# A change to a kernel

A Trainium2 kernel in raw Bass. Each change is traced through the code before it is run; then its result is given, and at the end why.

## The inputs

From the reference program:

~~~python
kernel_name = 'mk_prb_d2_jaxref_r8_cc65b2'
~~~

The reference program's inputs, by name, type and shape:

~~~text
L0_attn_x: float32 [16, 512, 128]
L0_attn_Wq: float32 [128, 128]
L0_attn_Wk: float32 [128, 128]
L0_attn_Wv: float32 [128, 128]
L0_attn_Wo: float32 [128, 128]
L0_attn_biases: float32 [16, 65]
L0_attn_tau: float32 [16]
L0_ffn_w_gate: float32 [352, 128]
L0_ffn_w_up: float32 [352, 128]
L0_ffn_w_down: float32 [128, 352]
L1_attn_w_qkv: float32 [128, 384]
L1_attn_w_out: float32 [128, 128]
L1_ffn_gate_w: float32 [4, 128]
L1_ffn_eg: float32 [4, 344, 128]
L1_ffn_eu: float32 [4, 344, 128]
L1_ffn_ed: float32 [4, 128, 344]
L1_ffn_sg: float32 [344, 128]
L1_ffn_su: float32 [344, 128]
L1_ffn_sd: float32 [128, 344]
~~~

## The kernel

This version passes the check below. Parts that the changes do not touch are left out, as marked.

~~~python
from contextlib import ExitStack
import numpy as np
import concourse.bass as bass
from concourse import mybir
from concourse.alu_op_type import AluOpType as ALU
ACT = mybir.ActivationFunctionType
AX_X = mybir.AxisListType.X
F32 = mybir.dt.float32
F16 = mybir.dt.float16
I32 = mybir.dt.int32
P = 128
L = 512
T = L // P
D = 128
H = 16
HD = D // H
R = 32
HG = P // R
G = H // HG
WINDOW = 64
MASKED = -1.0e30
NO_MIN = 3.0e38
NV = HD + 1
VW = H * NV + R - NV
I0 = 352
I1 = 344
E = 4
NE = E + 1
# ... lines 29 to 31 left out
BX = T * D // FP4
NT = I0 // FP4
BH = T * I0 // FP4
BW = (6 * D + I0) // FP4
HALF_STEP = 1.5 * 2.0 ** 22
EPS = 1e-5
SC = float(HD) ** -0.25
NQKV1 = 3 * D + E
STEPS = [(g, i) for g in range(G) for i in range(T)]
NS = len(STEPS)
SLOTS = NS * HG
BLOCKS_TO = [sum(i + 1 for _, i in STEPS[:n]) for n in range(NS + 1)]
NBLK = BLOCKS_TO[NS]
RING_AT = [0, 512, 1536, 3072]
NPB = 4
NLIN = 6
ATT = SLOTS
# ... lines 49 to 51 left out
HID_AMAX, HID_STEP, HID_SCALED = (18, 19, 34, 35), 36, (38, 39, 40, 41)
HID_MAGIC, HID_ADD, HID_SUB, HID_MUL = (48, 50, 52, 54), (56, 58, 60, 62), (57, 59, 61, 63), (64, 66, 68, 70)
TURN_H, FUTURE_V, FUTURE_Y = (ATT + 11, ATT + 13, ATT + 13, ATT + 15), ATT + 61, ATT + 63
WO, WO_LAST, ADD_X1 = (L1 + 7, L1 + 8, L1 + 9, L1 + 11), L1 + 12, L1 + 13
TURN_X1, QKV1 = L1 + 19, L1 + 20
ROPE1 = (1, 1, 3, 3)
KV, TURN_Q32 = (L1 + 29, L1 + 29, L1 + 31), L1 + 30
LIN = [L1 + (35, 37, 39, 41, 43, 45, 49, 51)[v // 2] for v in range(H)]
INTRA = (L1 + 40, L1 + 42, L1 + 46, L1 + 53)
TOT, TURN_O1 = (L1 + 55, L1 + 57, L1 + 59, L1 + 61), L1 + 63
ROUTER = L1 + 31
GATE1 = [L1 + p for p in (25, 28, 31, 33, 35, 38, 40, 42, 44, 47, 49, 52, 54, 57, 60)]
DOWN1 = [GATE1[3 * e + 2] + 4 for e in range(NE - 1)] + [L1 + 65]
STORE_Y = L1 + 70
TURN_STACK0, TURN_STACK1 = (33, ATT + 1), QKV1 + 8
TURNS = (("x", (TURN_X,)), ("xq", (TURN_XQ,)), ("hid", TURN_H), ("xn1", (TURN_X1,)),
         ("q32", (TURN_Q32,)), ("intra", INTRA), ("o1", (TURN_O1,)))
EXTRAS = (("fx", (FUTURE_X,)), ("fv", (FUTURE_V,)), ("fy", (FUTURE_Y,)), ("kv", KV), ("lin", LIN), ("tot", TOT))
def at(table, p):
    return [(name, k) for name, places in table for k, place in enumerate(places) if place == p]
class Signal:
    def __init__(self, sem, per):
        self.sem, self.per = sem, per
    def at(self, b, k):
        return b * self.per + k
class Schedule:
    def __init__(self, nb):
        self.nb = nb
        self.turn, self.score, self.g_ps, self.g_taken = {}, {}, {}, {}
        self.units, taken = [], [0, 0]
        def gate_ticket(key, k):
            self.g_ps[key], self.g_taken[key] = len(self.g_ps), taken[k]
            taken[k] += 1
        for f, s in self.slots():
# ... lines 86 to 88 left out
            for b, p in self.beside(f, s):
                if p in INTRA and p % 2 == 0:
                    self.turn["intra", b, INTRA.index(p)] = len(self.turn)
            for blk in self.blocks(f, s):
                self.turn[("probs",) + blk] = len(self.turn)
            for b, p in self.beside(f, s):
# ... lines 95 to 102 left out
                for layer, places in enumerate((GATE0, GATE1)):
                    if p in places:
                        self.units.append((layer, b, places.index(p)))
                        gate_ticket(("gate", layer, b, places.index(p)), 0)
                    if p - 1 in places:
                        gate_ticket(("up", layer, b, places.index(p - 1)), 1)
        self.unit = {key: n for n, key in enumerate(self.units)}
    def has(self, b):
        return 0 <= b < self.nb
    def slots(self):
        for f in range(-1, self.nb + 2):
            for s in range(SLOTS if f <= self.nb else 8):
                yield f, s
    def beside(self, f, s):
        return [(b, SLOTS * (f - b + 1) + s) for b in range(f - 2, f + 2) if self.has(b)]
    def blocks(self, f, s):
        b, m = divmod(NS * f + s // HG - 2, NS)
        if s % 2 or not self.has(b):
            return []
        return [(b, m, k) for k in (s % HG, s % HG + 1) if k <= STEPS[m][1]]
    def blocks_before(self, f, s):
        if s % HG:
            return []
        return [blk for back in (4, 2) for blk in self.blocks(*divmod(SLOTS * f + s - back, SLOTS))]
def build(nc, x, wq, wk, wv, wo, wo_pad, bias, tau, tau_col_in, wg, wu, wd, wqkv1, wout1, eg, eu, ed,
          cos, sin, ident, tri, inv_row, inv_col, head_mask, head_of, suffix, sel, lower, out):
    NB = x.shape[0]
    plan = Schedule(NB)
    has = plan.has
    with ExitStack() as ctx:
        def sb(name, shape, dt=F32):
            return ctx.enter_context(nc.sbuf_tensor(name, shape, dt))
        def signal(name, per=1):
            return Signal(ctx.enter_context(nc.semaphore(name)), per)
        identf = sb("identf", [P, P])
        ident16 = sb("ident16", [P, P], F16)
        cos_t = sb("cos_t", [P, T, HD])
        sin_t = sb("sin_t", [P, T, HD])
        tri_t = sb("tri_t", [P, P])
        suffix_t = sb("suffix_t", [P, T, T - 1])
        head_of_t = sb("head_of_t", [P, H])
        inv_col_t = sb("inv_col_t", [P, T])
        lower_t = sb("lower_t", [P, E, E])
        head_mask_t = sb("head_mask_t", [P, H, NV])
        sel_t = sb("sel_t", [P, HG * NV])
        bias_t = sb("bias_t", [P, 1 + H, 256])
        tau_t = sb("tau_t", [P, H])
        tau_col = sb("tau_col", [P, 1])
        tau_row = sb("tau_row", [P, T, H])
        tau_future = sb("tau_future", [P, L])
        minus_half = sb("minus_half", [P, T])
        eps_t = sb("eps_t", [P, T])
        wqkv0_t = sb("wqkv0_t", [P, 3 * D])
        wo_t = sb("wo_t", [P, D])
        wo_pad_t = sb("wo_pad_t", [P, G, D])
        wgq = sb("wgq", [P, 384])
        wuq = sb("wuq", [P, 384])
        wdq = sb("wdq", [P, 3, D])
        wqkv1_t = sb("wqkv1_t", [P, NQKV1])
        wout1_t = sb("wout1_t", [P, D])
        eg_t = sb("eg_t", [P, NE, I1])
        eu_t = sb("eu_t", [P, NE, I1])
        ed_t = sb("ed_t", [P, NE, 3, D])
        x_t = sb("x_t", [P, T, D])
        x1 = sb("x1", [P, T, D])
        stats = sb("stats", [P, 2, T, 6])
        moments = sb("moments", [P, 2, T, 2])
        rstd = sb("rstd", [P, 2, T])
        shift = sb("shift", [P, 2, T])
        xn = sb("xn", [P, T, D])
# ... lines 173 to 185 left out
        kx = [sb(f"kx{k}", [P, T, H, R], F16) for k in range(2)]
        vx0 = sb("vx0", [P, 2, T, VW])
        vx1 = sb("vx1", [P, T, VW])
        qkT0 = sb("qkT0", [P, G, 2, L], F16)
        qkT1 = sb("qkT1", [P, G, 2, L], F16)
        x_future = sb("x_future", [P, 2, T - 1])
        v_future = sb("v_future", [P, T - 1, H])
        y_future = sb("y_future", [P, T - 1, D])
        hid = sb("hid", [P, T * I0])
        hqT = sb("hqT", [P, T, 3, P])
        ring = sb("ring", [P, 5120])
        neg_max = sb("neg_max", [P, 2, HG])
        row_sum = sb("row_sum", [P, 2, HG])
        row_rcp = sb("row_rcp", [P, 2, HG])
        pb = sb("pb", [P, NPB, HG * P])
        o_stack = sb("o_stack", [P, G, L])
        lin = sb("lin", [P, NLIN, T, P])
        nd = sb("nd", [P, G, L])
        elu_m = sb("elu_m", [P, 3, 2 * D])
        qT32 = sb("qT32", [P, L])
        oT = qT32
        den = sb("den", [P, 2, H])
        state = sb("state", [P, T - 1, H * NV])
        state_d = sb("state_d", [P, H * NV])
        gl = sb("gl", [P, T, E])
        gmax = sb("gmax", [P, T])
        gs = sb("gs", [P, 4, T, E])
        gsum = sb("gsum", [P, 2, T])
        gcmp = sb("gcmp", [P, 2, T, E, E])
        comb = sb("comb", [P, T, E])
        tanh_t = sb("tanh_t", [P, 2, L])
        h1 = sb("h1", [P, 2, 3, L])
        ps = ctx.enter_context(nc.psum_tensor("ps", [P, 8, 512], F32))
        def bank(k):
            return ps[:, k, :]
        def bank16(k):
            return ps[:, k, :].bitcast(F16)
        def score_bank(q):
            return q % 2
        def turn_bank(q):
            return 2 + q % 2
        PV, G0, G1, Y = 4, 5, 6, 7
        WEIGHT_BANKS = (PV, Y, 1)
        s_first = signal("first_constants_loaded")
# ... lines 230 to 240 left out
        y_out = signal("y_stored", 16)
        two = lambda name, per=1: [signal(f"{name}_{k}", per) for k in range(2)]
        stats_ok = two("stats_ready", T)
        mom_ok = two("moments_ready", T)
        var_ok = two("variance_ready")
        rstd_ok = two("rstd_ready")
        shift_ok = two("norm_shift_ready")
        xn_ok = two("xn_ready", T)
        x_step_ok = signal("x_fp4_step_ready", 3)
        x_scaled = signal("x_fp4_scaled")
# ... lines 251 to 258 left out
        h_fp4 = signal("hidden_fp4_ready", T)
        prod_ok = two("rope_products", T)
        qk_ok = two("rope_ready", T)
        hi_ok = two("stack_high", 2 * T)
        lo_ok = two("stack_low", 2 * T)
        st0_ok = two("stack0_turned", 16 * 2 * T)
        st1_ok = signal("stack1_turned", 16 * 2 * T)
        glog_ok = signal("router_logits_stored", T)
        elum_ok = signal("elu_negative_part", T)
        elue_ok = signal("elu_exp", T)
        elu_ok = signal("elu_ready", T)
        s_ps = signal("scores_in_psum")
        s_taken = signal("scores_taken")
        t_ps = signal("turned_in_psum")
        t_taken = two("turned_taken")
        g_ps = signal("gates_in_psum")
        g_taken = two("gates_taken")
        y_ps = signal("output_in_psum", 1 + NE)
        y_taken = signal("output_taken", 1 + NE)
        pv_ps = signal("pv_in_psum", NBLK)
        os_ok = signal("o_stack_ready", G)
        exp_ok = signal("exp_with_sum", NS * HG)
        rcp_ok = signal("row_rcp_ready", NS)
        p_ok = signal("probs_scaled", NS * HG)
        tanh_ok = signal("tanh_ready")
        kvd_ok = signal("state_masked", T - 2)
        st_ok = signal("state_ready", T - 2)
        den_ok = signal("denominator_ready", T)
        dr_ok = signal("denominator_rcp", T)
        r_ok = signal("router_step", 16)
        rexp_ok = signal("router_exp")
        acc_ok = signal("accumulated", E * T)
        first = [(identf[:, :], ident), (wqkv0_t[:, 0:D], wq), (wqkv0_t[:, D:2 * D], wk), (wqkv0_t[:, 2 * D:], wv),
                 (cos_t[:, :, :], cos), (sin_t[:, :, :], sin), (suffix_t[:, :, :], suffix)]
        fp4_weights = []
        for k, w in enumerate((wg, wu)):
            for c, (r0, n) in enumerate(CH0):
                fp4_weights.append((hid[0:n, (3 * k + c) * D:(3 * k + c + 1) * D], w[r0:r0 + n, :]))
        fp4_weights.append((hid[:, 6 * D:6 * D + I0], wd))
        inv_row_t = ring[:, 0:L]
        consts = [
            (inv_row_t, inv_row), (inv_col_t[:, :], inv_col), (head_of_t[:, :], head_of),
            (tau_t[:, :], bass.AP(tau.tensor, 0, [[0, P], [1, H]])), (tau_col[:, :], tau_col_in),
        ]
        consts_late = [(bias_t[:, 1:1 + H, 64:256], bias), (wo_t[:, :], wo), (wo_pad_t[:, :, :], wo_pad)]
        consts_layer1 = [
            (wqkv1_t[:, :], wqkv1), (tri_t[:, :], tri), (head_mask_t[:, :, :], head_mask), (lower_t[:, :, :], lower),
            (sel_t[:, :], sel.rearrange("p r c -> p (r c)")),
            (wout1_t[:, :], wout1), (eg_t[:, :, :], eg), (eu_t[:, :, :], eu),
        ]
        for c, (r0, n) in enumerate(CH1):
            consts_layer1.append((ed_t[0:n, :, c, :], ed[:, r0:r0 + n, :].rearrange("e i d -> i e d")))
        N_FIRST, N_WLOAD, N_CONST, N_LATE, N_L1 = (16 * len(v) for v in (first, fp4_weights, consts, consts_late, consts_layer1))
        def ring_of(i, r):
            w = (i + 1) * P
            return ring[:, RING_AT[i] + r * w:RING_AT[i] + (r + 1) * w]
        def block_index(b, m, k):
            return NBLK * b + BLOCKS_TO[m] + k
        def gate_out(layer, u):
            if layer == 0:
                return P, I0, hid[:, u * I0:(u + 1) * I0]
            e, c = divmod(u, 3)
            return CH1[c][1], L, h1[0:CH1[c][1], e % 2, c, :]
        def gate_out_free(eng, layer, b, u):
            if layer == 0:
                if has(b - 1):
                    eng.wait_ge(t_ps.sem, plan.turn["hid", b - 1, u] + 1)
            else:
                e, c = divmod(u, 3)
                if c == 0 and (b or e >= 2):
                    eng.wait_ge(y_ps.sem, y_ps.at(b, e) if e >= 2 else y_ps.at(b - 1, 5 + e))
        def gate_stored(layer, b, u):
            return plan.g_taken["gate", layer, b, u] + 1
        def blocks(ap):
            return ap.rearrange("p (n k) -> p n k", k=FP4)
        block = ctx.enter_context(nc.Block())
        @block.sync
        def _(sp):
            def load(b):
                sp.dma_start(x_t[:, :, :], x[bass.ds(b, 1)].rearrange("b (t p) d -> p (b t) d", p=P)).then_inc(x_in.sem, 16)
            def load_residual(b):
                sp.dma_start(x1[:, :, :], x[bass.ds(b, 1)].rearrange("b (t p) d -> p (b t) d", p=P)).then_inc(x1_in.sem, 16)
            def store(b):
                sp.wait_ge(y_taken.sem, y_taken.at(b, 1 + NE))
                sp.dma_start(out[bass.ds(b, 1)].rearrange("b (t p) d -> p (b t) d", p=P), x1[:, :, :]).then_inc(y_out.sem, 16)
            def turn_stack0(b, half):
                sp.wait_ge(lo_ok[0].sem, lo_ok[0].at(b, 2 * T))
                if has(b - 1):
                    sp.wait_ge(s_ps.sem, plan.score["score", b - 1, (half + 1) * SLOTS // 2 - 1] + 1)
                groups = slice(half * G // 2, (half + 1) * G // 2)
                heads = slice(half * H // 2, (half + 1) * H // 2)
                for t in range(T):
                    for a, v in enumerate((qx[0], kx[0])):
                        sp.dma_start_transpose(qkT0[:, groups, a, t * P:(t + 1) * P],
                                               v[:, t, heads, :].rearrange("p h r -> p (h r)")).then_inc(st0_ok[half].sem, 16)
            def turn_stack1(b, t):
                sp.wait_ge(lo_ok[1].sem, lo_ok[1].at(b, 2 * t + 2))
                if t == 0 and has(b - 1):
                    sp.wait_ge(s_ps.sem, plan.score["lin", b - 1, H - 1] + 1)
                for a, v in enumerate((qx[1], kx[1])):
                    sp.dma_start_transpose(qkT1[:, :, a, t * P:(t + 1) * P],
                                           v[:, t, :, :].rearrange("p h r -> p (h r)")).then_inc(st1_ok.sem, 16)
            load(0)
            for dst, src in first:
                sp.dma_start(dst, src).then_inc(s_first.sem, 16)
            for dst, src in fp4_weights:
                sp.dma_start(dst, src).then_inc(s_wload.sem, 16)
            for dst, src in consts:
                sp.dma_start(dst, src).then_inc(s_const.sem, 16)
            for dst, src in consts_late:
                sp.dma_start(dst, src).then_inc(s_late.sem, 16)
            for dst, src in consts_layer1:
                sp.dma_start(dst, src).then_inc(s_l1.sem, 16)
            load_residual(0)
            for f, s in plan.slots():
                for b, p in plan.beside(f, s):
                    if p == 3 and has(b + 1):
                        sp.wait_ge(xn_ok[0].sem, xn_ok[0].at(b, T))
                        load(b + 1)
                    if p in TURN_STACK0:
                        turn_stack0(b, TURN_STACK0.index(p))
                    if 0 <= p - TURN_STACK1 < T:
                        turn_stack1(b, p - TURN_STACK1)
                    if p == STORE_Y:
                        store(b)
                    if p == STORE_Y + 1 and has(b + 1):
                        sp.wait_ge(y_out.sem, y_out.at(b, 16))
                        load_residual(b + 1)
            sp.wait_ge(y_out.sem, y_out.at(NB - 1, 16))
        @block.vector
        def _(dve):
            def fp4_steps(src, buf, n, done, b):
                amax, step, rcp = (buf[:, k, 0:n] for k in (0, 1, 0))
                dve.tensor_reduce(amax, blocks(src), AX_X, ALU.max, apply_absolute_value=True).then_inc(done.sem, 1)
                dve.wait_ge(done.sem, done.at(b, 1))
                dve.tensor_scalar(step, amax, 1.0 / 6.0, 1e-12, ALU.mult, ALU.max).then_inc(done.sem, 1)
                dve.wait_ge(done.sem, done.at(b, 2))
                dve.reciprocal(rcp, step).then_inc(done.sem, 1)
            def fp4_magic(m, a, done, b, k=0):
                dve.tensor_scalar(m.bitcast(I32), a.bitcast(I32), 0x7F800000, None, ALU.bitwise_and).then_inc(done.sem, 1)
                dve.wait_ge(done.sem, done.at(b, k + 1))
                dve.tensor_scalar(m, m, 1.0, HALF_STEP, ALU.max, ALU.mult).then_inc(done.sem, 1)
# ... lines 401 to 408 left out
            for k in range(2):
                ones = vx0[:, k, :, 0:H * NV].rearrange("p t (h c) -> p t h c", c=NV)[:, :, :, HD]
                dve.memset(ones, 1.0)
            dve.memset(bias_t[:, 0, :], 0.0).then_inc(s_set.sem, 1)
            W, WM = hid[:, 0:BW * FP4], ring[:, L:L + BW * FP4]
            def weights(s):
# ... lines 415 to 434 left out
                if s == 19:
                    dve.wait_ge(s_const.sem, N_CONST)
                    dve.memset(y_future[:, :, :], 0.0)
                    dve.memset(bias_t[:, 1:1 + H, 0:64], 0.0)
                    dve.tensor_scalar(tau_future[:, :], inv_row_t, tau_col[:, 0:1], 0.0, ALU.mult, ALU.max)
                    dve.tensor_tensor(tau_row[:, :, :], inv_col_t[:, :].unsqueeze(2).broadcast_to([P, T, H]),
                                      tau_t[:, :].unsqueeze(1).broadcast_to([P, T, H]), ALU.mult).then_inc(s_set.sem, 1)
            def norm_stats(b, layer, src):
                for t in range(T):
                    dve.bn_stats(stats[:, layer, t, :], src[:, t, :]).then_inc(stats_ok[layer].sem, 1)
                for t in range(T):
                    dve.wait_ge(stats_ok[layer].sem, stats_ok[layer].at(b, t + 1))
                    dve.nop(nofuse=True)
                    dve.bn_aggr(moments[:, layer, t, :], stats[:, layer, t, :]).then_inc(mom_ok[layer].sem, 1)
            def norm_shift(b, layer):
                dve.wait_ge(rstd_ok[layer].sem, rstd_ok[layer].at(b, 1))
                dve.scalar_tensor_tensor(out=shift[:, layer, :], in0=moments[:, layer, :, 0], scalar=-1.0, in1=rstd[:, layer, :],
                                         op0=ALU.mult, op1=ALU.mult).then_inc(shift_ok[layer].sem, 1)
# ... lines 453 to 470 left out
            def biased(b, s):
# ... lines 472 to 475 left out
                dve.wait_ge(s_ps.sem, q + 1)
                if r == 0 and NS * b + n >= T:
                    bb, m = divmod(NS * b + n - T, NS)
                    dve.wait_ge(t_ps.sem, plan.turn["probs", bb, m, i] + 1)
                src, dst = bank(score_bank(q))[:, 0:w * P], ring_of(i, r)
                if w <= 2:
                    add = bias_t[:, 1 + h, 256 - w * P:256]
                else:
                    half = w * P // 2
                    src = src.rearrange("p (a n) -> p a n", a=2)
                    dst = dst.rearrange("p (a n) -> p a n", a=2)
                    add = bias_t[:, 0:h + 2:h + 1, 256 - half:256]
                dve.tensor_tensor_reduce(out=dst, in0=src, in1=add, scale=-1.0, scalar=NO_MIN, op0=ALU.add, op1=ALU.min,
                                         accum_out=neg_max[:, n % 2, r:r + 1]).then_inc(s_taken.sem, 1)
            def row_rcp_of(b, m):
                dve.wait_ge(exp_ok.sem, exp_ok.at(b, HG * (m + 1)))
                if NS * b + m >= 2:
                    dve.wait_ge(p_ok.sem, HG * (NS * b + m - 1))
                dve.reciprocal(row_rcp[:, m % 2, :], row_sum[:, m % 2, :]).then_inc(rcp_ok.sem, 1)
            def from_scores(b, name, k):
# ... lines 496 to 503 left out
                elif name == "fy":
                    dve.tensor_copy(y_future[0:H, :, :], src[0:H, 0:(T - 1) * D].rearrange("p (i d) -> p i d", d=D)).then_inc(s_taken.sem, 1)
                elif name == "kv":
                    if k >= 2:
# ... lines 508 to 526 left out
            def silu(layer, b, u):
                rows, n, v = gate_out(layer, u)
                k = plan.unit[layer, b, u]
                dve.wait_ge(tanh_ok.sem, k + 1)
                gate_out_free(dve, layer, b, u)
                dve.scalar_tensor_tensor(out=v, in0=tanh_t[0:rows, k % 2, 0:n], scalar=1.0, in1=bank(G0)[0:rows, 0:n],
                                         op0=ALU.add, op1=ALU.mult).then_inc(g_taken[0].sem, 1)
            def hidden(layer, b, u):
                rows, n, v = gate_out(layer, u)
                dve.wait_ge(g_ps.sem, plan.g_ps["up", layer, b, u] + 1)
                dve.wait_ge(g_taken[0].sem, gate_stored(layer, b, u))
                dve.scalar_tensor_tensor(out=v, in0=v, scalar=0.5, in1=bank(G1)[0:rows, 0:n],
                                         op0=ALU.mult, op1=ALU.mult).then_inc(g_taken[1].sem, 1)
            def elu_low(b, t):
                dve.wait_ge(qk_ok[1].sem, qk_ok[1].at(b, t + 1))
                if t >= 3:
                    dve.wait_ge(elu_ok.sem, elu_ok.at(b, t - 2))
                dve.tensor_scalar(elu_m[:, t % 3, :], qk[:, t, :], 0.0, None, ALU.min).then_inc(elum_ok.sem, 1)
            def elu_high(b, t):
                dve.wait_ge(elue_ok.sem, elue_ok.at(b, t + 1))
                dve.scalar_tensor_tensor(out=qk[:, t, :], in0=qk[:, t, :], scalar=0.0, in1=elu_m[:, t % 3, :],
                                         op0=ALU.max, op1=ALU.add).then_inc(elu_ok.sem, 1)
# ... lines 549 to 590 left out
            def accumulate(b, e):
                dve.wait_ge(y_ps.sem, y_ps.at(b, e + 2))
                y = bank(Y).rearrange("p (t d) -> p t d", t=T)
                if e < E:
# ... lines 595 to 606 left out
            def hidden_amax(b, t):
                dve.wait_ge(g_taken[1].sem, plan.g_taken["up", 0, b, t] + 1)
                dve.tensor_reduce(q_step[:, 0, t * NT:(t + 1) * NT], blocks(hid[:, t * I0:(t + 1) * I0]), AX_X, ALU.max,
                                  apply_absolute_value=True).then_inc(h_amax_ok.sem, 1)
            def hidden_step(b):
                dve.wait_ge(h_amax_ok.sem, h_amax_ok.at(b, T))
                dve.tensor_scalar(q_step[:, 1, :], q_step[:, 0, :], 1.0 / 6.0, 1e-12, ALU.mult, ALU.max).then_inc(h_step_ok.sem, 1)
                dve.wait_ge(h_step_ok.sem, h_step_ok.at(b, 1))
                dve.reciprocal(q_step[:, 0, :], q_step[:, 1, :]).then_inc(h_step_ok.sem, 1)
            def hidden_magic(b, t):
                tile = slice(t * I0, (t + 1) * I0)
                dve.wait_ge(h_scaled.sem, h_scaled.at(b, t + 1))
                fp4_magic(q_m[:, tile], hid[:, tile], h_magic, b, 2 * t)
            def products(b, p):
                for layer, places in enumerate((GATE0, GATE1)):
                    if p - 1 in places:
                        silu(layer, b, places.index(p - 1))
                    if p - 2 in places:
                        hidden(layer, b, places.index(p - 2))
            def urgent(b, p):
# ... lines 627 to 630 left out
                if p == ADD_X1:
                    dve.wait_ge(y_ps.sem, y_ps.at(b, 1))
                    dve.wait_ge(x1_in.sem, x1_in.at(b, 16))
                    dve.tensor_tensor(x1[:, :, :], x1[:, :, :], bank(Y).rearrange("p (t d) -> p t d", t=T),
# ... lines 635 to 694 left out
        def _(pool):
# ... lines 696 to 700 left out
            def by_block(v, n):
                return v.unsqueeze(2).broadcast_to([P, n, FP4])
            def times_block(dst, src, v, n, done):
                pool.tensor_tensor(blocks(dst), blocks(src), by_block(v, n), ALU.mult).then_inc(done.sem, 1)
            def rstd_of(b, layer):
                pool.wait_ge(mom_ok[layer].sem, mom_ok[layer].at(b, T))
                pool.tensor_tensor(rstd[:, layer, :], moments[:, layer, :, 1], eps_t[:, :], ALU.add).then_inc(var_ok[layer].sem, 1)
                pool.wait_ge(var_ok[layer].sem, var_ok[layer].at(b, 1))
                pool.tensor_tensor(rstd[:, layer, :], rstd[:, layer, :], minus_half[:, :], ALU.pow).then_inc(rstd_ok[layer].sem, 1)
            def rope_add(b, layer, t):
                pool.wait_ge(prod_ok[layer].sem, prod_ok[layer].at(b, t + 1))
                pool.tensor_tensor(qk[:, t, :], prod[:, t % 2, 0, :], prod[:, t % 2, 1, :], ALU.add).then_inc(qk_ok[layer].sem, 1)
            def stack_low(b, layer, t):
                pool.wait_ge(hi_ok[layer].sem, hi_ok[layer].at(b, 2 * t + 2))
                q = qk[:, t, 0:D].rearrange("p (h x) -> p h x", x=HD)
                kk = qk[:, t, D:2 * D].rearrange("p (h x) -> p h x", x=HD)
                pool.tensor_tensor(qx[layer][:, t, :, 16:24], q, qx[layer][:, t, :, 0:8], ALU.subtract).then_inc(lo_ok[layer].sem, 1)
                pool.tensor_tensor(kx[layer][:, t, :, 8:16], kk, kx[layer][:, t, :, 0:8], ALU.subtract).then_inc(lo_ok[layer].sem, 1)
            def scale_probs(b, m, r):
                g, i = STEPS[m]
                pool.wait_ge(rcp_ok.sem, rcp_ok.at(b, m + 1))
                e = ring_of(i, r)
                pool.tensor_scalar(e, e, row_rcp[:, m % 2, r:r + 1], tau_row[:, i, HG * g + r:HG * g + r + 1],
                                   ALU.mult, ALU.add).then_inc(p_ok.sem, 1)
            def part(v, t):
                return v[:, t * I0:(t + 1) * I0]
            def beside(b, p):
# ... lines 728 to 747 left out
                if p in HID_SCALED:
                    t = HID_SCALED.index(p)
                    pool.wait_ge(h_step_ok.sem, h_step_ok.at(b, 2))
                    times_block(part(hid, t), part(hid, t), q_step[:, 0, t * NT:(t + 1) * NT], NT, h_scaled)
                if p in HID_ADD:
                    t = HID_ADD.index(p)
                    pool.wait_ge(h_magic.sem, h_magic.at(b, 2 * t + 2))
                    pool.tensor_tensor(part(hid, t), part(hid, t), part(q_m, t), ALU.add).then_inc(h_added.sem, 1)
                if p in HID_SUB:
                    t = HID_SUB.index(p)
                    pool.wait_ge(h_added.sem, h_added.at(b, t + 1))
                    pool.tensor_tensor(part(hid, t), part(hid, t), part(q_m, t), ALU.subtract).then_inc(h_rounded.sem, 1)
                if p in HID_MUL:
                    t = HID_MUL.index(p)
                    pool.wait_ge(h_rounded.sem, h_rounded.at(b, t + 1))
                    times_block(part(hid, t), part(hid, t), q_step[:, 1, t * NT:(t + 1) * NT], NT, h_fp4)
# ... lines 764 to 771 left out
            for f, s in plan.slots():
                if f == -1 and s == 10:
                    pool.memset(ones, 1.0).then_inc(s_setp.sem, 1)
                if f == 0 and s == 0:
                    pool.wait_ge(s_set.sem, 5)
                before = NS * f + s // HG - 1
                if has(before // NS):
                    scale_probs(before // NS, before % NS, s % HG)
                for b, p in plan.beside(f, s):
                    beside(b, p)
        @block.scalar
        def _(act):
            def turned(key, dst, width=L):
                q = plan.turn[key]
                act.wait_ge(t_ps.sem, q + 1)
                act.copy(dst, bank(turn_bank(q))[:, 0:width]).then_inc(t_taken[q % 2].sem, 1)
            def store_v(b, layer, t):
                if layer == 0:
                    act.wait_ge(prod_ok[0].sem, prod_ok[0].at(b, t + 1))
                    if b >= 2:
                        act.wait_ge(pv_ps.sem, pv_ps.at(b - 2, NBLK))
                    dst = vx0[:, b % 2, t, :]
                else:
                    act.wait_ge(glog_ok.sem, glog_ok.at(b, t + 1))
                    dst = vx1[:, t, :]
                act.copy(dst[:, 0:H * NV].rearrange("p (h c) -> p h c", c=NV)[:, :, 0:HD],
                         bank(G0 + t % 2)[:, 2 * D:3 * D].rearrange("p (h x) -> p h x", x=HD)).then_inc(g_taken[t % 2].sem, 1)
            def stack_high(b, layer, t):
                if layer:
                    act.wait_ge(elu_ok.sem, elu_ok.at(b, t + 1))
                else:
                    act.wait_ge(qk_ok[0].sem, qk_ok[0].at(b, t + 1))
                    if t == 0 and has(b - 1):
                        act.wait_ge(st0_ok[1].sem, st0_ok[1].at(b, 0))
                q = qk[:, t, 0:D].rearrange("p (h x) -> p h x", x=HD).unsqueeze(2).broadcast_to([P, H, 2, HD])
                kk = qk[:, t, D:2 * D].rearrange("p (h x) -> p h x", x=HD).unsqueeze(2).broadcast_to([P, H, 2, HD])
                act.copy(qx[layer][:, t, :, 0:16].rearrange("p h (a x) -> p h a x", x=HD), q).then_inc(hi_ok[layer].sem, 1)
                act.copy(kx[layer][:, t, :, :].rearrange("p h (a x) -> p h a x", x=16)[:, :, :, 0:HD], kk).then_inc(hi_ok[layer].sem, 1)
            def exp_with_sum(b, s):
                n, r = divmod(s, HG)
                act.wait_ge(s_taken.sem, plan.score["score", b, s] + 1)
                if r == 0 and NS * b + n >= 2:
                    act.wait_ge(rcp_ok.sem, NS * b + n - 1)
                e = ring_of(STEPS[n][1], r)
                act.activation(e, e, ACT.Exp, bias=neg_max[:, n % 2, r:r + 1], scale=-1.0,
                               accum_out=row_sum[:, n % 2, r:r + 1]).then_inc(exp_ok.sem, 1)
            def store_probs(b, m, k):
                c, q = block_index(b, m, k), plan.turn["probs", b, m, k]
                act.wait_ge(t_ps.sem, q + 1)
                if c >= NPB:
                    act.wait_ge(pv_ps.sem, c - NPB + 1)
                act.activation(pb[:, c % NPB, :], bank(turn_bank(q)), ACT.Relu).then_inc(t_taken[q % 2].sem, 1)
            def store_o(b, g):
                act.wait_ge(pv_ps.sem, pv_ps.at(b, BLOCKS_TO[T * (g + 1)]))
                if g == 0 and b:
                    act.wait_ge(y_ps.sem, y_ps.at(b - 1, 1))
                act.copy(o_stack[:, g, :], bank(PV)).then_inc(os_ok.sem, 1)
            def tanh_gate(layer, b, u):
                rows, n, v = gate_out(layer, u)
                k = plan.unit[layer, b, u]
                act.wait_ge(g_ps.sem, plan.g_ps["gate", layer, b, u] + 1)
                if k >= 2:
                    act.wait_ge(g_taken[0].sem, gate_stored(*plan.units[k - 2]))
                act.activation(tanh_t[0:rows, k % 2, 0:n], bank(G0)[0:rows, 0:n], ACT.Tanh, scale=0.5).then_inc(tanh_ok.sem, 1)
            def elu_exp(b, t):
                act.wait_ge(elum_ok.sem, elum_ok.at(b, t + 1))
                act.activation(elu_m[:, t % 3, :], elu_m[:, t % 3, :], ACT.Exp).then_inc(elue_ok.sem, 1)
            def norm(b, layer, src, dst):
                act.wait_ge(shift_ok[layer].sem, shift_ok[layer].at(b, 1))
                for t in range(T):
                    act.activation(dst[:, t, :], src[:, t, :], ACT.Identity, bias=shift[:, layer, t:t + 1],
                                   scale=rstd[:, layer, t:t + 1]).then_inc(xn_ok[layer].sem, 1)
            def beside(b, p):
# ... lines 845 to 854 left out
                for layer, places in enumerate((GATE0, GATE1)):
                    if p in places:
                        tanh_gate(layer, b, places.index(p))
                for name, t in at((("hid", TURN_H),), p):
                    turned(("hid", b, t), hqT[:, t, :, :].rearrange("p c n -> p (c n)"), 3 * P)
# ... lines 860 to 873 left out
                if p in INTRA:
                    g = INTRA.index(p)
                    turned(("intra", b, g), nd[:, g, :])
                if p == TURN_O1:
                    turned(("o1", b, 0), oT[:, :])
            act.wait_ge(s_set.sem, 3)
            def store_weights():
                for k in range(3):
                    act.wait_ge(s_wT.sem, k + 1)
                    src = bank(WEIGHT_BANKS[k])
                    if k < 2:
                        act.copy((wgq, wuq)[k][:, :], src[:, 0:384]).then_inc(s_wTs.sem, 1)
                    else:
                        act.copy(wdq[:, 0:2, :], src[:, 0:2 * D].rearrange("p (c d) -> p c d", c=2)).then_inc(s_wTs.sem, 1)
                        act.copy(wdq[0:CH0[2][1], 2, :], src[0:CH0[2][1], 2 * D:3 * D]).then_inc(s_wTs.sem, 1)
            for f, s in plan.slots():
                if f == -1 and s == GATE0[0]:
# ... lines 891 to 910 left out
        def _(pe):
# ... lines 912 to 914 left out
            def turn_weights():
                pe.wait_ge(s_wq.sem, 9)
                for k in range(2):
                    for c in range(3):
                        last = pe.transpose(bank(WEIGHT_BANKS[k])[:, c * P:(c + 1) * P], hid[:, (3 * k + c) * D:(3 * k + c + 1) * D], idf)
                    last.then_inc(s_wT.sem, 1)
                for c, (r0, n) in enumerate(CH0):
                    last = pe.transpose(bank(WEIGHT_BANKS[2])[0:n, c * P:(c + 1) * P], hid[:, 6 * D + r0:6 * D + r0 + n], idf)
                last.then_inc(s_wT.sem, 1)
            def score_ticket(key):
                q = plan.score[key]
                if q >= 2:
                    pe.wait_ge(s_taken.sem, q - 1)
                return bank(score_bank(q))
            def turn_ticket(key):
                q = plan.turn[key]
                if q >= 2:
                    pe.wait_ge(t_taken[q % 2].sem, q // 2)
                return q
            def wait_turned(key):
                q = plan.turn[key]
                pe.wait_ge(t_taken[q % 2].sem, q // 2 + 1)
            def turn(key, src):
                o = bank(turn_bank(turn_ticket(key)))
                for t in range(T):
                    last = pe.transpose(o[:, t * P:(t + 1) * P], src(t), idf)
                last.then_inc(t_ps.sem, 1)
            def gate_bank_free(key, k):
                if plan.g_taken[key]:
                    pe.wait_ge(g_taken[k].sem, plan.g_taken[key])
            def qkv(b, layer, t):
                w = wqkv1_t if layer else wqkv0_t
                gate_bank_free(("qkv", layer, b, t), t % 2)
                if t == 0:
                    wait_turned(("xn1" if layer else "x", b, 0))
                pe.matmul(bank(G0 + t % 2)[:, 0:w.shape[1]], (xn1T if layer else xnT)[:, t * P:(t + 1) * P], w[:, :],
                          start=True, stop=True).then_inc(g_ps.sem, 1)
            def scores(b, s):
                n, r = divmod(s, HG)
                g, i = STEPS[n]
                rows = slice(R * r, R * (r + 1))
                if s % (SLOTS // 2) == 0:
                    pe.wait_ge(st0_ok[2 * s // SLOTS].sem, st0_ok[2 * s // SLOTS].at(b + 1, 0))
                o = score_ticket(("score", b, s))
                pe.matmul(o[:, 0:(i + 1) * P], qkT0[rows, g, 0, i * P:(i + 1) * P], qkT0[rows, g, 1, 0:(i + 1) * P],
                          start=True, stop=True).then_inc(s_ps.sem, 1)
            def turn_probs(b, m, k):
                i = STEPS[m][1]
                if k == 0:
                    pe.wait_ge(p_ok.sem, p_ok.at(b, HG * (m + 1)))
                o = bank(turn_bank(turn_ticket(("probs", b, m, k))))
                for r in range(HG):
                    last = pe.transpose(o[:, r * P:(r + 1) * P], ring_of(i, r)[:, k * P:(k + 1) * P], idf)
                last.then_inc(t_ps.sem, 1)
            def pv(b, m, k):
# ... lines 970 to 974 left out
                if i == 0 and k == 0 and G * b + g:
                    pe.wait_ge(os_ok.sem, os_ok.at(b, g))
                for r in range(HG):
                    v0 = NV * (HG * g + r)
                    last = pe.matmul(bank(PV)[R * r:R * (r + 1), i * P:(i + 1) * P], vx0[:, b % 2, k, v0:v0 + R],
                                     pb[:, c % NPB, r * P:(r + 1) * P], start=(k == 0), stop=(k == i))
                last.then_inc(pv_ps.sem, 1)
            def into_scores(b, name, k):
# ... lines 983 to 991 left out
                elif name == "fy":
                    o = score_ticket((name, b, k))
                    pe.wait_ge(s_taken.sem, plan.score["fv", b, 0] + 1)
                    for i in range(T - 1):
                        last = pe.matmul(o[0:H, i * D:(i + 1) * D], v_future[:, i, :], wo_t[:, :], start=True, stop=True)
                elif name == "kv":
                    pe.wait_ge(elu_ok.sem, elu_ok.at(b, k + 1))
# ... lines 999 to 1001 left out
                elif name == "lin":
                    g, r = divmod(k, HG)
                    rows = slice(R * r, R * (r + 1))
                    if k == 0:
                        pe.wait_ge(st1_ok.sem, st1_ok.at(b + 1, 0))
                    o = score_ticket((name, b, k))
                    for t in range(T):
                        ts = slice(t * P, (t + 1) * P)
                        last = pe.matmul(o[:, ts], qkT1[rows, g, 1, ts], qkT1[rows, g, 0, ts], start=True, stop=True)
                else:
                    if k == 0:
# ... lines 1013 to 1016 left out
                    o = score_ticket((name, b, k))
                    ts = slice(k * P, (k + 1) * P)
                    if k:
                        pe.matmul(o[:, 0:H * NV], qT32[:, ts], state[:, k - 1, :], start=True, stop=False)
                    for g in range(G):
                        last = pe.matmul(o[:, g * HG * NV:(g + 1) * HG * NV], nd[:, g, ts], sel_t[:, :], start=(k == 0), stop=(g == G - 1 or k == 0))
                last.then_inc(s_ps.sem, 1)
            def gate(layer, b, u):
# ... lines 1025 to 1034 left out
            def up(layer, b, u):
                gate_bank_free(("up", layer, b, u), 1)
                if layer == 0:
                    last = pe.matmul(bank(G1)[:, 0:I0], xqT[:, u * P:(u + 1) * P], wuq[:, 0:I0], start=True, stop=True)
                else:
                    e, c = divmod(u, 3)
                    r0, n = CH1[c]
                    last = pe.matmul(bank(G1)[0:n, :], eu_t[:, e, r0:r0 + n], xn1T[:, :], start=True, stop=True)
                last.then_inc(g_ps.sem, 1)
            def turn_hidden(b, t):
                if t == 0:
                    pe.wait_ge(h_fp4.sem, h_fp4.at(b, T))
                o = bank(turn_bank(turn_ticket(("hid", b, t))))
                for c, (r0, n) in enumerate(CH0):
                    last = pe.transpose(o[0:n, c * P:(c + 1) * P], hid[:, t * I0 + r0:t * I0 + r0 + n], idf)
                last.then_inc(t_ps.sem, 1)
            def down0(b, t):
                if t == 0 and b:
                    pe.wait_ge(y_taken.sem, y_taken.at(b, 0))
                wait_turned(("hid", b, t))
                for c, (r0, n) in enumerate(CH0):
                    pe.matmul(bank(Y)[:, t * D:(t + 1) * D], hqT[0:n, t, c, :], wdq[0:n, c, :], start=(t == 0 and c == 0), stop=False)
            def attention_out(b, t):
                if t == 0:
                    pe.wait_ge(os_ok.sem, os_ok.at(b, G - 1))
                    pe.wait_ge(s_taken.sem, plan.score["fy", b, 0] + 1)
                ts = slice(t * P, (t + 1) * P)
                o = bank(Y)[:, t * D:(t + 1) * D]
                if t < T - 1:
                    pe.matmul(o, tau_future[:, ts], y_future[:, t, :], start=False, stop=False)
                for g in range(G - 1):
                    pe.matmul(o, o_stack[:, g, ts], wo_pad_t[:, g, :], start=False, stop=False)
            def attention_out_last(b):
                pe.wait_ge(os_ok.sem, os_ok.at(b, G))
                for t in range(T):
                    last = pe.matmul(bank(Y)[:, t * D:(t + 1) * D], o_stack[:, G - 1, t * P:(t + 1) * P], wo_pad_t[:, G - 1, :],
                                     start=False, stop=(t == T - 1))
                last.then_inc(y_ps.sem, 1)
            def intra(b, g):
                pe.wait_ge(s_taken.sem, plan.score["lin", b, HG * g + HG - 1] + 1)
                o = bank(turn_bank(turn_ticket(("intra", b, g))))
                for t in range(T):
                    for r in range(HG):
                        v = HG * g + r
                        last = pe.matmul(o[R * r:R * (r + 1), t * P:(t + 1) * P], vx1[:, t, NV * v:NV * v + R],
                                         lin[:, v % NLIN, t, :], start=True, stop=True)
                last.then_inc(t_ps.sem, 1)
            def down1(b, e, t):
                if t == 0:
                    pe.wait_ge(g_taken[1].sem, plan.g_taken["up", 1, b, 3 * e + 2] + 1)
                    pe.wait_ge(y_taken.sem, y_taken.at(b, e + 1))
                    if e == E:
                        wait_turned(("o1", b, 0))
                o = bank(Y)[:, t * D:(t + 1) * D]
                ts = slice(t * P, (t + 1) * P)
                if e == E:
                    pe.matmul(o, oT[:, ts], wout1_t[:, :], start=True, stop=False)
                for c, (r0, n) in enumerate(CH1):
                    last = pe.matmul(o, h1[0:n, e % 2, c, ts], ed_t[0:n, e, c, :], start=(c == 0 and e < E), stop=(c == 2))
                if t == T - 1:
                    last.then_inc(y_ps.sem, 1)
            def beside(b, p):
                if p == TURN_X:
# ... lines 1098 to 1104 left out
                for layer, places in enumerate((GATE0, GATE1)):
                    if p in places:
                        gate(layer, b, places.index(p))
                    if p - 1 in places:
                        up(layer, b, places.index(p - 1))
                for name, t in at((("hid", TURN_H),), p):
                    turn_hidden(b, t)
                if p in WO:
                    down0(b, WO.index(p))
                    attention_out(b, WO.index(p))
                if p == WO_LAST:
                    attention_out_last(b)
# ... lines 1117 to 1124 left out
                if p in INTRA and p % 2:
                    intra(b, INTRA.index(p))
                if p == TURN_O1:
                    pe.wait_ge(s_taken.sem, plan.score["tot", b, T - 1] + 1)
# ... lines 1129 to 1132 left out
            for f, s in plan.slots():
# ... lines 1134 to 1147 left out
                for b, p in plan.beside(f, s):
                    if p in INTRA and p % 2 == 0:
                        intra(b, INTRA.index(p))
                for b, p in plan.beside(f, s):
                    for name, k in at(EXTRAS, p):
# ... lines 1153 to 1157 left out
def shape_constants():
    f = np.float32
    pos = np.arange(L, dtype=f)
    inv = (1.0 / f(10000.0) ** (np.arange(HD // 2, dtype=f) / f(HD // 2))).astype(f)
    ang = pos[:, None] * inv[None, :]
    c, s = np.cos(ang, dtype=f), np.sin(ang, dtype=f)
    cos = (np.concatenate([c, c], 1) * f(SC)).reshape(T, P, HD).transpose(1, 0, 2)
    sin = (np.concatenate([-s, s], 1) * f(SC)).reshape(T, P, HD).transpose(1, 0, 2)
    p = np.arange(P)
    head_mask = np.zeros((P, H, 9), f)
    for h in range(H):
        head_mask[HD * h:HD * (h + 1), h, :] = 1
    suffix = np.zeros((P, T, T - 1), f)
    for j in range(T):
        suffix[:, j, 0:j] = 1
    sel = np.zeros((P, HG, NV), f)
    for r in range(HG):
        for c in range(NV):
            sel[R * r + c, r, c] = 1
    head_of = (p[:, None] // HD == np.arange(H)[None, :]).astype(f)
    lower = np.broadcast_to(np.tril(np.ones((E, E), f), -1), (P, E, E))
    return {
        "cos": cos, "sin": sin, "ident": np.eye(P, dtype=f),
        "tri": (p[:, None] <= p[None, :]).astype(f),
        "inv_row": np.broadcast_to(f(1) / (pos + 1), (P, L)), "inv_col": (f(1) / (pos + 1)).reshape(T, P).T,
        "head_mask": head_mask, "head_of": head_of, "suffix": suffix, "sel": sel, "lower": lower,
    }
def kernel(**inputs):
    from concourse import bacc
    from concourse.bass_utils import run_bass_kernel_spmd
    a = {k: np.asarray(v) for k, v in inputs.items()}
    b = a["L0_attn_biases"]
    behind = np.arange(P)[:, None] + WINDOW - np.arange(192)[None, :]
    bias = np.where((behind >= 0) & (behind <= WINDOW), b[:, np.clip(behind, 0, WINDOW)],
                    np.where(behind < 0, np.float32(MASKED), np.float32(0))).astype(np.float32).transpose(1, 0, 2)
    wo = a["L0_attn_Wo"].T
    wo_pad = np.zeros((G, HG, R, D), np.float32)
    wo_pad[:, :, 0:HD, :] = wo.reshape(G, HG, HD, D)
    s = lambda e, w: np.concatenate([a[f"L1_ffn_{e}"], a[f"L1_ffn_{w}"][None]], 0)
    data = {
        "x": a["L0_attn_x"], "wq": a["L0_attn_Wq"].T, "wk": a["L0_attn_Wk"].T, "wv": a["L0_attn_Wv"].T,
        "wo": wo, "wo_pad": wo_pad.transpose(1, 2, 0, 3).reshape(P, G, D), "bias": bias, "tau": a["L0_attn_tau"],
        "tau_col_in": np.concatenate([a["L0_attn_tau"], np.zeros(P - H, np.float32)])[:, None],
        "wg": a["L0_ffn_w_gate"], "wu": a["L0_ffn_w_up"], "wd": a["L0_ffn_w_down"],
        "wqkv1": np.concatenate([a["L1_attn_w_qkv"], a["L1_ffn_gate_w"].T], 1), "wout1": a["L1_attn_w_out"],
        "eg": s("eg", "sg").transpose(2, 0, 1), "eu": s("eu", "su").transpose(2, 0, 1),
        "ed": s("ed", "sd").transpose(0, 2, 1),
    } | shape_constants()
    nc = bacc.Bacc("TRN2", target_bir_lowering=False, num_devices=1, dynamic_dma_scratch_size=8192)
    arrays, args = {}, {}
    for name, v in data.items():
        v = np.ascontiguousarray(v)
        arrays[name] = v
        args[name] = nc.dram_tensor(name, v.shape, mybir.dt.from_np(v.dtype), kind="ExternalInput").ap()
    out = nc.dram_tensor("out", a["L0_attn_x"].shape, F32, kind="ExternalOutput").ap()
    build(nc, out=out, **args)
    r = run_bass_kernel_spmd(nc, [arrays], core_ids=[0])
    return r.results[0]["out"]
~~~

## The check

Each version is built for the chip and then run in the instruction-level simulator with its race detector on. The run must end, and the outputs must be finite and agree with the reference within bounds. A version can fail by a data race, a semaphore race, a deadlock, NaN or inf, wrong values, a read of memory that it has not written, or a refusal by the build. The simulator fills memory that was never written with NaN and refuses most reads of bytes that still belong to an earlier tile. The race detector takes semaphore waits and drains, with what follows from them, as order. Queue order serves between TensorE's matmuls and transposes, except in the row-tile case below; on another engine it does not order a compute instruction's write after an earlier compute instruction's read, whatever the distance. It also counts as data races, when nothing orders them, two engines on one PSUM bank and 32-partition quadrant, reads included; two matmuls from different row tiles of one tiling mode into one bank and quadrant; and two Pool instructions in which different Q7 cores both read or both write the same 16 partitions, the cores being counted from each operand's start partition. A wait on an engine's compute instruction covers its earlier compute instructions. Most reads of SBUF or PSUM bytes last written under another tensor's name are refused, padding included.

## Change 1, to the kernel above

~~~diff
--- before.py
+++ after.py
@@ -64,6 +64,7 @@
 DOWN1 = [GATE1[3 * e + 2] + 4 for e in range(NE - 1)] + [L1 + 65]
 STORE_Y = L1 + 70
 TURN_STACK0, TURN_STACK1 = (33, ATT + 1), QKV1 + 8
+PACK_O = tuple(NS * (g + 1) + 9 for g in range(G))
 TURNS = (("x", (TURN_X,)), ("xq", (TURN_XQ,)), ("hid", TURN_H), ("xn1", (TURN_X1,)),
          ("q32", (TURN_Q32,)), ("intra", INTRA), ("o1", (TURN_O1,)))
 EXTRAS = (("fx", (FUTURE_X,)), ("fv", (FUTURE_V,)), ("fy", (FUTURE_Y,)), ("kv", KV), ("lin", LIN), ("tot", TOT))
@@ -124,7 +125,7 @@
         if s % HG:
             return []
         return [blk for back in (4, 2) for blk in self.blocks(*divmod(SLOTS * f + s - back, SLOTS))]
-def build(nc, x, wq, wk, wv, wo, wo_pad, bias, tau, tau_col_in, wg, wu, wd, wqkv1, wout1, eg, eu, ed,
+def build(nc, x, wq, wk, wv, wo, bias, tau, tau_col_in, wg, wu, wd, wqkv1, wout1, eg, eu, ed,
           cos, sin, ident, tri, inv_row, inv_col, head_mask, head_of, suffix, sel, lower, out):
     NB = x.shape[0]
     plan = Schedule(NB)
@@ -154,7 +155,6 @@
         eps_t = sb("eps_t", [P, T])
         wqkv0_t = sb("wqkv0_t", [P, 3 * D])
         wo_t = sb("wo_t", [P, D])
-        wo_pad_t = sb("wo_pad_t", [P, G, D])
         wgq = sb("wgq", [P, 384])
         wuq = sb("wuq", [P, 384])
         wdq = sb("wdq", [P, 3, D])
@@ -198,7 +198,8 @@
         row_sum = sb("row_sum", [P, 2, HG])
         row_rcp = sb("row_rcp", [P, 2, HG])
         pb = sb("pb", [P, NPB, HG * P])
-        o_stack = sb("o_stack", [P, G, L])
+        o_stack = sb("o_stack", [P, 2, L])
+        o_rows = sb("o_rows", [P, L])
         lin = sb("lin", [P, NLIN, T, P])
         nd = sb("nd", [P, G, L])
         elu_m = sb("elu_m", [P, 3, 2 * D])
@@ -277,6 +278,7 @@
         y_taken = signal("output_taken", 1 + NE)
         pv_ps = signal("pv_in_psum", NBLK)
         os_ok = signal("o_stack_ready", G)
+        or_ok = two("o_rows_ready", 16 * HG * G // 2)
         exp_ok = signal("exp_with_sum", NS * HG)
         rcp_ok = signal("row_rcp_ready", NS)
         p_ok = signal("probs_scaled", NS * HG)
@@ -300,7 +302,7 @@
             (inv_row_t, inv_row), (inv_col_t[:, :], inv_col), (head_of_t[:, :], head_of),
             (tau_t[:, :], bass.AP(tau.tensor, 0, [[0, P], [1, H]])), (tau_col[:, :], tau_col_in),
         ]
-        consts_late = [(bias_t[:, 1:1 + H, 64:256], bias), (wo_t[:, :], wo), (wo_pad_t[:, :, :], wo_pad)]
+        consts_late = [(bias_t[:, 1:1 + H, 64:256], bias), (wo_t[:, :], wo)]
         consts_layer1 = [
             (wqkv1_t[:, :], wqkv1), (tri_t[:, :], tri), (head_mask_t[:, :, :], head_mask), (lower_t[:, :, :], lower),
             (sel_t[:, :], sel.rearrange("p r c -> p (r c)")),
@@ -358,6 +360,13 @@
                 for a, v in enumerate((qx[1], kx[1])):
                     sp.dma_start_transpose(qkT1[:, :, a, t * P:(t + 1) * P],
                                            v[:, t, :, :].rearrange("p h r -> p (h r)")).then_inc(st1_ok.sem, 16)
+            def pack_o(b, g):
+                sp.wait_ge(os_ok.sem, os_ok.at(b, g + 1))
+                if g == 0 and b:
+                    sp.wait_ge(y_ps.sem, y_ps.at(b - 1, 1))
+                for r in range(HG):
+                    h = HG * g + r
+                    sp.dma_start(o_rows[HD * h:HD * (h + 1), :], o_stack[R * r:R * r + HD, g % 2, :]).then_inc(or_ok[g % 2].sem, 16)
             load(0)
             for dst, src in first:
                 sp.dma_start(dst, src).then_inc(s_first.sem, 16)
@@ -379,6 +388,8 @@
                         turn_stack0(b, TURN_STACK0.index(p))
                     if 0 <= p - TURN_STACK1 < T:
                         turn_stack1(b, p - TURN_STACK1)
+                    if p in PACK_O:
+                        pack_o(b, PACK_O.index(p))
                     if p == STORE_Y:
                         store(b)
                     if p == STORE_Y + 1 and has(b + 1):
@@ -823,9 +834,9 @@
                 act.activation(pb[:, c % NPB, :], bank(turn_bank(q)), ACT.Relu).then_inc(t_taken[q % 2].sem, 1)
             def store_o(b, g):
                 act.wait_ge(pv_ps.sem, pv_ps.at(b, BLOCKS_TO[T * (g + 1)]))
-                if g == 0 and b:
-                    act.wait_ge(y_ps.sem, y_ps.at(b - 1, 1))
-                act.copy(o_stack[:, g, :], bank(PV)).then_inc(os_ok.sem, 1)
+                if G * b + g >= 2:
+                    act.wait_ge(or_ok[g % 2].sem, 16 * HG * (G // 2 * b + g // 2))
+                act.copy(o_stack[:, g % 2, :], bank(PV)).then_inc(os_ok.sem, 1)
             def tanh_gate(layer, b, u):
                 rows, n, v = gate_out(layer, u)
                 k = plan.unit[layer, b, u]
@@ -1056,18 +1067,14 @@
                     pe.matmul(bank(Y)[:, t * D:(t + 1) * D], hqT[0:n, t, c, :], wdq[0:n, c, :], start=(t == 0 and c == 0), stop=False)
             def attention_out(b, t):
                 if t == 0:
-                    pe.wait_ge(os_ok.sem, os_ok.at(b, G - 1))
                     pe.wait_ge(s_taken.sem, plan.score["fy", b, 0] + 1)
-                ts = slice(t * P, (t + 1) * P)
-                o = bank(Y)[:, t * D:(t + 1) * D]
                 if t < T - 1:
-                    pe.matmul(o, tau_future[:, ts], y_future[:, t, :], start=False, stop=False)
-                for g in range(G - 1):
-                    pe.matmul(o, o_stack[:, g, ts], wo_pad_t[:, g, :], start=False, stop=False)
+                    pe.matmul(bank(Y)[:, t * D:(t + 1) * D], tau_future[:, t * P:(t + 1) * P], y_future[:, t, :], start=False, stop=False)
             def attention_out_last(b):
-                pe.wait_ge(os_ok.sem, os_ok.at(b, G))
+                for k in range(2):
+                    pe.wait_ge(or_ok[k].sem, or_ok[k].at(b + 1, 0))
                 for t in range(T):
-                    last = pe.matmul(bank(Y)[:, t * D:(t + 1) * D], o_stack[:, G - 1, t * P:(t + 1) * P], wo_pad_t[:, G - 1, :],
+                    last = pe.matmul(bank(Y)[:, t * D:(t + 1) * D], o_rows[:, t * P:(t + 1) * P], wo_t[:, :],
                                      start=False, stop=(t == T - 1))
                 last.then_inc(y_ps.sem, 1)
             def intra(b, g):
@@ -1191,12 +1198,10 @@
     bias = np.where((behind >= 0) & (behind <= WINDOW), b[:, np.clip(behind, 0, WINDOW)],
                     np.where(behind < 0, np.float32(MASKED), np.float32(0))).astype(np.float32).transpose(1, 0, 2)
     wo = a["L0_attn_Wo"].T
-    wo_pad = np.zeros((G, HG, R, D), np.float32)
-    wo_pad[:, :, 0:HD, :] = wo.reshape(G, HG, HD, D)
     s = lambda e, w: np.concatenate([a[f"L1_ffn_{e}"], a[f"L1_ffn_{w}"][None]], 0)
     data = {
         "x": a["L0_attn_x"], "wq": a["L0_attn_Wq"].T, "wk": a["L0_attn_Wk"].T, "wv": a["L0_attn_Wv"].T,
-        "wo": wo, "wo_pad": wo_pad.transpose(1, 2, 0, 3).reshape(P, G, D), "bias": bias, "tau": a["L0_attn_tau"],
+        "wo": wo, "bias": bias, "tau": a["L0_attn_tau"],
         "tau_col_in": np.concatenate([a["L0_attn_tau"], np.zeros(P - H, np.float32)])[:, None],
         "wg": a["L0_ffn_w_gate"], "wu": a["L0_ffn_w_up"], "wd": a["L0_ffn_w_down"],
         "wqkv1": np.concatenate([a["L1_attn_w_qkv"], a["L1_ffn_gate_w"].T], 1), "wout1": a["L1_attn_w_out"],
~~~

### Trace

1. The hunks in order.
   - A table `PACK_O = tuple(NS * (g + 1) + 9 for g in range(G))` is added.
   - `wo_pad` leaves the signature of `build`, and `wo_pad_t` goes.
   - `o_stack` shrinks from `[P, G, L]` to `[P, 2, L]`, and `o_rows` `[P, L]` is new.
   - `or_ok`, two semaphores with per = `16 * HG * G // 2`, is new.
   - `consts_late` loses one load.
   - SP gains `pack_o`: one wait on `os_ok`, one on `y_ps`, then four DMAs from `o_stack` to `o_rows`.
   - The SP loop calls it at `p in PACK_O`, between the stack turns and the store.
   - ACT `store_o` swaps its `y_ps` wait for an `or_ok` wait and writes slot `g % 2`.
   - PE `attention_out` loses its `os_ok` wait and the `wo_pad_t` matmuls. `attention_out_last` waits for both `or_ok` and multiplies `o_rows` by `wo_t`.
   - The host drops `wo_pad`.

2. Constants. T = 512/128 = 4, H = 16, HG = 128/32 = 4, G = 4, HD = 8. NS = len(STEPS) = 16, SLOTS = 64, ATT = 64. BLOCKS_TO[4] = 10 and NBLK = 40. `or_ok` per = 16·4·4//2 = 128. PACK_O = (25, 41, 57, 73).

3. Build side. `data` no longer carries `wo_pad` and `build` no longer takes it, so `**args` matches. `N_LATE` is computed from the list, now two loads, so 32. Per partition, `wo_pad_t` frees 2048 bytes and `o_stack` frees 4096, while `o_rows` takes 2048, so space falls. No printed line still names `wo_pad_t`. No refusal shows here.

4. Operands of the new DMAs. Source: `o_stack[R * r:R * r + HD, g % 2, :]`, 8 partitions by 512 fp32. Destination: `o_rows[8h:8h+8, :]`, the same shape and dtype. For g = 0, r = 0..3 the destinations are partitions 0, 8, 16, 24. For g = 3 they are 96, 104, 112, 120, ending at 127. Both sides are SBUF, with neither cast nor transpose, so SP may issue them. All 128 rows are written before the final matmul if its count holds. Row 8h + c holds head h, channel c, which matches row 8h + c of `wo`. Legal, and the arithmetic is the padded product with its zero rows removed.

5. Counts on `or_ok`. Semaphore 0 collects g = 0 and g = 2, 64 each, so 128 per b. `or_ok[k].at(b + 1, 0)` = 128(b+1) covers both. In `store_o`, b = 0, g = 2 waits for 64; b = 0, g = 3 waits for 64 on the other; b = 1, g = 0 waits for 16·4·2 = 128; the last group of b = 1, g = 3, waits for 16·4·3 = 192. Could a later pack fill the 64 early? The pack of g = 2 waits on `os_ok` 3, whose increment follows the 64 wait on ACT. The Trainium skill's DMA page warns that two DMAs in flight sharing one semaphore can fool a partial count; here each wait asks for every increment issued so far. Closed.

6. Reuse of `o_rows`. The old guard on `y_ps.at(b - 1, 1)` moved from ACT to SP at g == 0. The last matmul of `attention_out_last(b - 1)` increments `y_ps`, and the four packs of b follow that wait on SP. The removed `os_ok` wait on PE is replaced by the `or_ok` waits, which follow it. Closed as to data order.

7. Now the place where `pack_o` is issued. `beside` yields `SLOTS * (f - b + 1) + s`. For b = 0, frame f = -1 gives p = 0..63 and frame f = 0 gives p = 64..127. Which frame holds the attention of b? `blocks` takes `divmod(NS * f + s // HG - 2, NS)`, so for b = 0 its first block comes in frame 0 at s = 8, p = 72. `scale_probs` uses `before = NS * f + s // HG - 1`, likewise frame 0. Attention therefore lies at ATT + s. A group of four steps spans 16 slots, so group g finishes its blocks somewhat past ATT + 16(g+1). PACK_O has 16(g+1)+9 with no ATT in it, and p = 25 is still in frame -1.

8. Is an early position only a harmless wait? SP issues in program order and a wait blocks what follows. At f = -1, s = 25, b = 0 SP runs `sp.wait_ge(os_ok.sem, os_ok.at(b, g + 1))`, which is `os_ok >= 1`. `TURN_STACK0` is (33, 65), so `turn_stack0(0, 0)` sits at s = 33 of the same frame, later on SP. The second half, at p = 65, is later still.

9. What raises `os_ok` to 1? The printed increment is the copy in `store_o(0, 0)`, behind `pv_ps.at(0, BLOCKS_TO[4])` = 10. `pv_ps` rises only on the last matmul of each `pv` block. A pv block consumes `pb`, from `store_probs`, which waits `t_ps` for ("probs", 0, m, k). `turn_probs(0, 0, 0)` waits `p_ok >= 4`. `p_ok` comes from `scale_probs`, after `rcp_ok >= 1`, after `exp_ok >= 4`. `exp_with_sum(0, 0)` waits `s_taken` for the score of slot 0, stored by `biased` after `s_ps`.

10. That score comes from `scores(0, 0)`: `s % 32 == 0`, so `pe.wait_ge(st0_ok[0].sem, st0_ok[0].at(1, 0))`, with per = 16·2·4 = 128. The eight transposing DMAs of `turn_stack0(0, 0)` each add 16, giving 128. No other printed line increments `st0_ok`. Some lines inside `pv` and `biased` are left out; the wait that ties a pv block to `store_probs` is likely among them.

11. The cycle: SP waits on `os_ok` 1 at p = 25; `os_ok` 1 needs pv; pv needs scaled probabilities; those need the scores; the scores need `st0_ok[0]` 128; that needs the SP DMAs at p = 33, behind the blocked wait. It depends on neither timing nor NB.

12. Could something fail before the stall? The `pack_o` DMAs never issue, so `o_rows` is neither written nor read, and `store_o` never runs. What runs before is setup and the norm and gate work of b = 0, untouched by the diff. `wo_t` is first read in "fy" at ATT + 63, not reached. No earlier fault is found.

13. Weighing: copy shapes, counts, slot reuse and the weight layout all hold. The one fault is the placement of `PACK_O` without the attention offset, certain on every schedule and met during the first batch. The forecast is a deadlock.

Verdict before the run: it deadlocks (chance of passing: 2 in 100).

### Result

The version deadlocked.

~~~text
DeadlockException: Deadlock detected!
simulate(): machine quiescent with 50 timeline(s) still parked — deadlock:
  core 0 I-10620: parked on SemWait { wait: SyncWait { sync_type: semaphore, id: 115, ant_name: Some("moments_ready_0"), wait_mode: sem_ge_imm, wait_value: Some(8), wait_reg: None }, receive_overhead_ns: 35 }
  core 0 I-1177: parked on SemWait { wait: SyncWait { sync_type: semaphore, id: 151, ant_name: Some("scores_in_psum"), wait_mode: sem_ge_imm, wait_value: Some(2), wait_reg: None }, receive_overhead_ns: 7 }
[cut]
~~~

## Trying a fix

Steps 7 to 11 found it. "scores_in_psum" for 2 is likely DVE's `biased` wait for the first score, behind "fx"; "moments_ready_0" for 8 is Pool's `rstd_of(1, 0)`, likely behind DVE. The printed message is cut, without SP's line. `PACK_O` needs `ATT`.

~~~diff
--- before.py
+++ after.py
@@ -65,5 +65,5 @@
 STORE_Y = L1 + 70
 TURN_STACK0, TURN_STACK1 = (33, ATT + 1), QKV1 + 8
-PACK_O = tuple(NS * (g + 1) + 9 for g in range(G))
+PACK_O = tuple(ATT + NS * (g + 1) + 9 for g in range(G))
 TURNS = (("x", (TURN_X,)), ("xq", (TURN_XQ,)), ("hid", TURN_H), ("xn1", (TURN_X1,)),
          ("q32", (TURN_Q32,)), ("intra", INTRA), ("o1", (TURN_O1,)))
~~~

`PACK_O` becomes (89, 105, 121, 137). Frame b then holds packs at slots 25, 41 and 57, and frame b + 1 the last at slot 9. The first stack turns precede them, and the last probability blocks of group g come at slot 16g + 22. The last pack likely precedes `WO_LAST`. Reuse waits and counts stay ordered. No tensor or semaphore is added; the risk is a left-out placement or a race hidden by the stall. Chance of passing: 90 in 100.

The patched version passed the check.

The pass confirms that adding `ATT` removes the stall and that the left-out placements allow it; the patched version was not run on a chip. It cures the fault, adding no wait and giving up no part of the change. Testing `p - ATT in PACK_O` in the SP loop, with the matching index, would serve as well. The readings of both waiters as DVE and Pool rested partly on left-out lines.

## Why change 1 failed

SP's stream is in program order, and a wait in it blocks every later DMA. A wait may therefore stand only behind the DMAs that its own count depends on. Before the change no SP wait named `os_ok`: PE held that wait, and the stack turns, which have waits of their own, did not stand behind it. The same cycle of waits would hang a chip; that is not run.

The trace in hindsight. The forecast was right, and steps 7 to 11 decided it. One false statement, harmless: step 12 says "What runs before is setup and the norm and gate work of b = 0". SP issues `load(1)` at p = 3, before the stall, and the message's value 8 = 1·4 + 4 shows Pool already at the norm of b = 1. The chain steps over left-out parts of `pv` and `biased`, as step 10 admits. The pass of the patched version also bears out steps 4 to 6 in the simulator: partition copies, `or_ok` counts and slot reuse.

To carry over. When a blocking wait is added to an in-order issuing stream at a tabulated place, compute that place in the schedule's own origin and check that nothing the wait depends on is issued later on the same stream.
